# A change to a kernel

A Trainium2 kernel in raw Bass. Each change is traced through the code before it is run; then its result is given, and at the end why.

## The inputs

The reference program's inputs, by name, type and shape:

~~~text
x: float32 [32, 128, 128]
ctx_768: float32 [32, 77, 96]
g_xattn: float32 [1]
g_ffn: float32 [1]
L0_xattn_norm_g: float32 [128]
L0_xattn_norm_b: float32 [128]
L0_xattn_tnorm_g: float32 [96]
L0_xattn_tnorm_b: float32 [96]
L0_xattn_Wq: float32 [128, 128]
L0_xattn_bq: float32 [128]
L0_xattn_Wk: float32 [96, 128]
L0_xattn_bk: float32 [128]
L0_xattn_Wv: float32 [96, 128]
L0_xattn_bv: float32 [128]
L0_ffn_w_router: float32 [128, 8]
L0_ffn_w1: float32 [8, 128, 128]
L0_ffn_w2: float32 [8, 128, 128]
~~~

## The kernel

This version passes the check below. Parts that the changes do not touch are left out, as marked.

~~~python
from contextlib import ExitStack
import concourse.bass as bass
from concourse import mybir
ALU = mybir.AluOpType
ACT = mybir.ActivationFunctionType
AX = mybir.AxisListType
F32 = mybir.dt.float32
F32R = mybir.dt.float32r
U32 = mybir.dt.uint32
G = 4
CH = 4
SPLITS = 2
SLOTS = 4
EPS = 1e-5
def landed(s, par, dmas=1):
    return dmas * (8 * (s - par) + 16)
def at(steps, n, name):
# ... lines 18 to 25 stand in the diff
    (1, "s1a2"), (1, "s1b2"),
]
# ... lines 28 to 34 stand in the diff
MAXP = ["hi", "lo"]
POST = ["recip", "scaled", "x1", "stats", "moments", "normed"]
# ... lines 37 to 39 left out
def flamingo_kernel(nc, x, ctx, g_xattn, g_ffn, norm_g, norm_b, tnorm_g, tnorm_b,
                    Wq, bq, Wk, bk, Wv, bv, w_router, w1, w2, out):
    B, T, D = x.shape
    N, L = ctx.shape[1:]
    E = w_router.shape[1]
    H = 16
    HD = D // H
    S = B // G
    GT = G * T
    NP = N + 1
    J = CH
# ... lines 51 to 57 stand in the diff
    VT = 2 * VC
    SCALE = float(HD) ** -0.5
    GATE_CUTS = (0, 2, 5, E)
    assert T == 128 and D == 128 and S % 2 == 0 and S >= 6 and E == 8
# ... lines 62 to 64 left out
    gates_dram = nc.dram_tensor("gates_scratch", [2, E, G, T], F32, kind="Internal").ap()
    with ExitStack() as stack:
        def sb(name, shape, dt=F32):
            return stack.enter_context(nc.sbuf_tensor(name, shape, dt))
        def sem(name):
            return stack.enter_context(nc.semaphore(name))
        def sems(name, n):
            return [sem(f"{name}{i}") for i in range(n)]
# ... lines 73 to 78 stand in the diff
        wq = sb("wq", [D, D])
        wk = sb("wk", [L, D])
        wv = sb("wv", [L + 1, D])
        wr = sb("wr", [D, E])
        w1_in = sb("w1_in", [D, E, D])
        w2_in = sb("w2_in", [D, E, D])
        w1_hi = sb("w1_hi", [D, E, D], F32R)
        w1_lo = sb("w1_lo", [D, E, D], F32R)
# ... lines 87 to 93 stand in the diff
        x_sb = sb("x_sb", [T, 2, G, D])
        ctx_sb = sb("ctx_sb", [N, 2, G, L])
        x_res = sb("x_res", [T, 2, G, D])
# ... lines 97 to 103 left out
        xnT = sb("xnT", [D, GT])
# ... lines 105 to 107 left out
        k_hi = sb("k_hi", [D, G, NP], F32R)
        k_lo = sb("k_lo", [D, G, NP], F32R)
        qs = sb("qs", [MR, 2, NC, GT], F32R)
        ks = sb("ks", [MR, 2, NC, J, G * NP], F32R)
        vs = sb("vs", [N, 2, G, H, VT])
# ... lines 113 to 135 left out
        gates = sb("gates", [T, E, G])
        gatesT = sb("gatesT", [G * E, T])
# ... lines 138 to 143 left out
        bank_s2 = [ps("s2_0"), ps("s2_1")]
        bank_h = [ps("h_0"), ps("h_1")]
# ... lines 146 to 152 stand in the diff
        x_in, ctx_in, res_in, first_in = sems("x_in", 2), sems("ctx_in", 2), sems("res_in", 2), sems("first_in", 2)
        ab_ready, ab_taken = sems("ab_ready", 2), sems("ab_taken", 2)
# ... lines 155 to 161 stand in the diff
        p_done, pv_done, o_taken, o_turned = sem("p_done"), sem("pv_done"), sem("o_taken"), sem("o_turned")
        post_d, post_p, late_d = sem("post_d"), sem("post_p"), sem("late_d")
        gate_d, gate_e, gate_p = sem("gate_d"), sem("gate_e"), sem("gate_p")
        g_stored = sems("g_stored", 2)
        g_in = [sems(f"g_in{par}_", len(GATE_CUTS) - 1) for par in range(2)]
        xT_done, hi_k, hi_q, v_done = sem("xT_done"), sem("hi_k"), sem("hi_q"), sem("v_done")
        h_ready, u_done, hs_done, y_done = sem("h_ready"), sem("u_done"), sem("hs_done"), sem("y_done")
# ... lines 169 to 174 stand in the diff
            eng.sem_inc(held_apart, 1)
        def ab(s, name):
            step = s + AB_SHIFT[name]
            k = sum(len(ab_order(t, S)) for t in range(-2, step)) + ab_order(step, S).index(name)
            return k % 2, k // 2 + 1
# ... lines 180 to 185 left out
        def slots(i, par):
# ... lines 187 to 189 left out
            for j in range(SLOTS):
                near = {k: batch(i, j + k) for k in range(-3, 4)}
                nxt = (i + 1, 1 - par) if exists(i + 1) else None
                third = (i + 2, par) if exists(i + 2) else None
                sf, d, pending, experts = ffn_units(i, j)
                ffn = (sf, par ^ d, pending, experts) if exists(sf) else (sf, par ^ d, None, (None,) * 3)
# ... lines 196 to 201 stand in the diff
            return exists(t) and not last(t)
        weigh_banks = [bank_y, bank_c, bank_s2[0], bank_s2[1]]
        @block.sync
        def _(sp):
            def load(s, par):
                sp.dma_start(ctx_sb[:, par], ctx_v[s]).then_inc(first_in[par], 16)
                sp.dma_start(x_sb[:, par], x_v[s]).then_inc(first_in[par], 16)
            def stack_k(s, par):
                if s >= 2:
                    sp.wait_ge(s2_ready, NC * G * (s - 1))
                    apart(sp)
                if s < 2:
                    sp.wait_ge(zeroed[par], 2)
# ... lines 215 to 227 stand in the diff
                src = q_lo if a else q_hi
                for term in ((0, 1), (2,))[a]:
                    r = QROWS * term
                    sp.dma_start(qs[r:r + QROWS, par].bitcast(F32), src[:, :].bitcast(F32))\
                        .then_inc(q_stacked[par], 16)
            def max_rows(s, par, j):
                bank, n = ab(s, f"mT{j}")
                sp.wait_ge(ab_taken[bank], n)
                sp.dma_start(qs[QR:MR, par, :, T * j:T * j + T].bitcast(F32),
                             mT[:, j % 2, :].bitcast(F32)).then_inc(m_in[j], 16)
            def spread_gates(s, par):
                bank, n = ab(s, "gates")
                sp.wait_ge(ab_taken[bank], n)
                sp.dma_start(gates_dram[par].rearrange("e b t -> (e b) t"), gatesT[:, :]).then_inc(g_stored[par], 16)
            def broadcast_gates(s, par, part):
                if part == 0:
                    sp.wait_ge(g_stored[par], landed(s, par))
                e0, e1 = GATE_CUTS[part], GATE_CUTS[part + 1]
                src = gates_dram[par, e0:e1].rearrange("e b t -> (e b t)").rearrange("(o n) -> o n", o=1)
                sp.dma_start(gb[:, par, e0:e1].rearrange("p e n -> p (e n)"),
                             src.broadcast_to([D, (e1 - e0) * GT])).then_inc(g_in[par][part], 16)
# ... lines 249 to 262 stand in the diff
                for i in range(J):
                    r = QR + SPLITS * i
# ... lines 265 to 270 stand in the diff
                        max_rows(*near[2])
                    if j == 1 and spread(i - 1):
                        spread_gates(i - 1, 1 - par)
                        broadcast_gates(i - 1, 1 - par, 0)
                    if j == 2 and spread(i - 1):
                        broadcast_gates(i - 1, 1 - par, 1)
# ... lines 277 to 286 stand in the diff
        @block.tensor
        def _(pe):
            def claim(s, name):
                bank, n = ab(s, name)
                if n > 1:
                    pe.wait_ge(ab_taken[bank], n - 1)
                return bank_ab[bank], ab_ready[bank]
            def transpose_ctx(s):
                pe.wait_ge(norm_d, at(NORM, s, "ctx_normed"))
                p, ready = claim(s, "ctxT")
                for b in range(G):
                    mm = nc.tensor.transpose(p[0:L, N * b:N * b + N], cn[:, b, :], ident[0:N, 0:N])
                mm.then_inc(ready, 1)
            def transpose_x(s):
                pe.wait_ge(norm_d, at(NORM, s, "x_normed"))
                p, ready = claim(s, "xT")
                for b in range(G):
                    mm = nc.tensor.transpose(p[:, T * b:T * b + T], xn[:, b, :], ident[:, :])
                mm.then_inc(ready, 1)
# ... lines 306 to 331 stand in the diff
            def max_turn(s, par, j):
                pe.wait_ge(max_d, at(MAXP, G * s + j, "lo"))
                p, ready = claim(s, f"mT{j}")
# ... lines 335 to 338 left out
            def scoresT(s, par, j, c):
# ... lines 340 to 347 left out
                for i in range(J):
                    mm = nc.tensor.matmul(p[0:N, T * i:T * i + T], ks[:, par, c, i, NP * j:NP * j + N],
                                          qs[:, par, c, T * j:T * j + T], start=True, stop=True)
                mm.then_inc(s2_ready, 1)
            def values(s, par, j, c):
                n = G * s + j
                m = NC * n + c
                if c == 0:
# ... lines 356 to 363 stand in the diff
                pe.wait_ge(p_done, m + 1)
                r = T * (c // 2)
                for i in range(J):
                    mm = nc.tensor.matmul(bank_c[VT * i:VT * i + VT, r:r + T], vs[:, par, j, NC * i + c, :],
# ... lines 368 to 370 left out
            def turn_heads(s, par, j):
# ... lines 372 to 375 left out
                for r in range(2, 4):
                    mm = nc.tensor.transpose(bank_c[:, T * r:T * r + T], oT[:, T * r - 2 * T:T * r - T], ident[:, :])
                mm.then_inc(o_turned, 1)
            def turn(s, par, j):
                pe.wait_ge(post_d, at(POST, G * s + j, "normed"))
                p, ready = claim(s, f"turn{j}")
                nc.tensor.transpose(p[:, 0:T], xn2[:, :], ident[:, :]).then_inc(ready, 1)
            def route(s, par, j):
                if (s, j) == (0, 0):
                    pe.wait_ge(experts_in, 16 * 3)
                pe.wait_ge(xT_done, G * s + j + 1)
                p, ready = claim(s, f"route{j}")
                nc.tensor.matmul(p[:, 0:E], xT32[:, j % 2, :], wr[:, :], start=True, stop=True).then_inc(ready, 1)
            def gates_turn(s):
                pe.wait_ge(gate_d, at(GATE, s, "gates"))
                p, ready = claim(s, "gates")
                nc.tensor.transpose(p[0:G * E, 0:T], gates[:, :, :].rearrange("t e b -> t (e b)"),
                                    ident[:, :]).then_inc(ready, 1)
            def hidden(s, par, e):
                if (s, e) == (0, 0):
                    pe.wait_ge(experts_made, 3)
                if e == 0:
                    pe.wait_ge(late_d, at(LATE, G * s + G - 1, "x_lo"))
                if last(s) and e >= 2:
                    pe.wait_ge(relu_done, e - 1)
                elif E * s + e >= 2:
                    pe.wait_ge(u_done, E * s + e - 1)
                p = bank_h[e % 2]
# ... lines 404 to 406 left out
            def output(s, par, e):
# ... lines 408 to 410 left out
                for b in range(G):
                    mm = nc.tensor.matmul(bank_y[:, D * b:D * b + D], hs[:, e % 2, T * b:T * b + T], w2s[:, e, :],
                                          start=(e == 0 and b == 0), stop=(e == E - 1), skip_group_check=True)
                mm.then_inc(y_done, 1)
            def output_alone(s, par, e):
# ... lines 416 to 420 left out
                if e in (2, 3):
                    pe.wait_ge(p_done, NC * G * (s + 1))
# ... lines 423 to 425 left out
                for b in range(G):
                    mm = nc.tensor.matmul(p[:, D * b:D * b + D], hs[:, e % 2, T * b:T * b + T], w2s[:, e, :],
# ... lines 428 to 436 stand in the diff
                    if near[-2]:
                        turn(*near[-2])
                    output_of = output_alone if last(sf) else output
# ... lines 440 to 461 left out
                    if j == 1 and nxt:
                        project_values(nxt[0])
                    if near[2]:
                        max_turn(*near[2])
# ... lines 466 to 480 stand in the diff
                        scores(*near[3], 0)
                    if near[1]:
# ... lines 483 to 488 left out
                        values(*near[0], 1)
                    if j == 2 and third:
# ... lines 491 to 496 stand in the diff
            def evacuate_xT(s):
                bank, n = ab(s, "xT")
                act.wait_ge(ab_ready[bank], n)
                nc.scalar.activation(xnT[:, :], bank_ab[bank][:, :], ACT.Identity, bias=col(NB_),
                                     scale=col(NG)).then_inc(ab_taken[bank], 1)
# ... lines 502 to 506 left out
            def max_store(s, par, j):
                bank, k = ab(s, f"mT{j}")
                act.wait_ge(ab_ready[bank], k)
                if j >= 2:
                    act.wait_ge(m_in[j - 2], 16 * s + 16)
                elif s > 0:
                    act.wait_ge(m_in[j + 2], 16 * s)
                nc.scalar.activation(mT[:, j % 2, :], bank_ab[bank][0:SPLITS * H, 0:T],
                                     ACT.Copy).then_inc(ab_taken[bank], 1)
            def gate_rows(s):
                bank, k = ab(s, "gates")
                act.wait_ge(ab_ready[bank], k)
                nc.scalar.activation(gatesT[:, :], bank_ab[bank][0:G * E, 0:T], ACT.Copy).then_inc(ab_taken[bank], 1)
            def evacuate_k(s, par):
# ... lines 521 to 527 stand in the diff
                                     ACT.Identity, bias=col(BK)).then_inc(hi_k, 1)
# ... lines 529 to 544 stand in the diff
                    nc.scalar.activation(vs[:, par].rearrange("n b (m o) k -> n o (b m) k", o=2)[:, odd, :, k:k + HD],
                                         bank_ab[bank][0:N, :].rearrange("n (m o d) -> n o m d", o=2, d=HD)[:, odd],
                                         ACT.Copy, scale=col(GX, N)).then_inc(done, 1)
            def evacuate_heads(s, par, j):
                act.wait_ge(pv_done, NC * (G * s + j) + NC)
                nc.scalar.activation(oT[:, :], bank_c[:, 0:2 * T], ACT.Copy).then_inc(o_taken, 1)
# ... lines 551 to 569 left out
            def relu_square(s, e):
# ... lines 571 to 573 left out
                nc.scalar.activation(u[:, e % 2, :], bank_h[e % 2][:, :], ACT.Relu).then_inc(relu_done, 1)
                act.wait_ge(relu_done, e + 1)
                act.wait_ge(y_done, n - 1)
                nc.scalar.activation(hs[:, e % 2, :], u[:, e % 2, :], ACT.Square).then_inc(hs_done, 1)
            def gate_exp(s):
# ... lines 579 to 593 stand in the diff
                    squared = relu_square if last(sf) else square
                    if near[-1]:
# ... lines 596 to 609 left out
                        exponent(*near[0], 2)
# ... lines 611 to 631 stand in the diff
            def stats(s, par):
                if s >= 2:
                    dve.wait_ge(ctx_in[par], landed(s - 2, par))
                else:
                    dve.wait_ge(first_in[par], 32)
                for b in range(G):
                    ins = nc.vector.bn_stats(c_st[:, b, :], ctx_sb[:, par, b, :])
                ins.then_inc(stats_d, 1)
                yield
                if s >= 2:
                    dve.wait_ge(x_in[par], landed(s - 2, par))
                for b in range(G):
                    ins = nc.vector.bn_stats(x_st[:, b, :], x_sb[:, par, b, :])
                ins.then_inc(stats_d, 1)
                yield
                dve.wait_ge(stats_d, at(STATS, s, "x_stats"))
                apart(dve)
                for b in range(G):
                    ins = nc.vector.bn_aggr(c_mv[:, b, :], c_st[:, b, :])
                ins.then_inc(stats_d, 1)
                for b in range(G):
                    ins = nc.vector.bn_aggr(x_mv[:, b, :], x_st[:, b, :])
                ins.then_inc(stats_d, 1)
                yield
            def normalise_ctx(s, par):
                dve.wait_ge(norm_p, at(NORM_P, s, "crstd"))
                for b in range(G):
                    ins = nc.vector.tensor_scalar(cn[:, b, :], ctx_sb[:, par, b, :], c_mv[:, b, 0:1],
                                                  nrm[0:N, 1, b:b + 1], ALU.subtract, ALU.mult)
                    if b == G - 1:
                        ins.then_inc(norm_d, 1)
                    if b % 2:
                        yield
            def normalise_x(s, par):
                dve.wait_ge(norm_p, at(NORM_P, s, "rstd"))
                for b in range(G):
                    ins = nc.vector.tensor_scalar(xn[:, b, :], x_sb[:, par, b, :], x_mv[:, b, 0:1],
                                                  nrm[:, 3, b:b + 1], ALU.subtract, ALU.mult)
                    if b == G - 1:
                        ins.then_inc(norm_d, 1)
                    if b % 2:
                        yield
            def low_keys(s, par):
# ... lines 675 to 681 stand in the diff
                                               op1=ALU.subtract).then_inc(ab_taken[bank], 1)
# ... lines 683 to 693 stand in the diff
                    bank, k = ab(s, f"s1{u}{j}")
                    dve.wait_ge(ab_ready[bank], k)
                    nc.vector.tensor_reduce(negm[:, :, c],
                                            bank_ab[bank][:, 0:J * NP].rearrange("t (i n) -> t i n", n=NP)[:, :, 0:N],
                                            AX.X, ALU.max, negate=True).then_inc(ab_taken[bank], 1)
# ... lines 699 to 819 left out
            def finish(s, par):
                dve.wait_ge(y_done, E * s + E)
                if s >= 2:
                    dve.wait_ge(stored[par], landed(s - 2, par))
                nc.vector.tensor_tensor(y_out[:, par].rearrange("t b d -> t (b d)"),
                                        x1[:, par].rearrange("t b d -> t (b d)"), bank_y[:, :],
                                        ALU.add).then_inc(y_added, 1)
            def chained(*stages):
                for stage in stages:
                    yield from stage
            def take(stage, count=1):
                for _ in range(count):
# ... lines 832 to 849 stand in the diff
                nc.vector.tensor_copy(w1_hi[:, :, :], w1_in[:, :, :]).then_inc(experts_made, 1)
                dve.wait_ge(tanh_done, 1)
                nc.vector.tensor_scalar(w2s[:, :, :], w2_in[:, :, :], col(GF), None, ALU.mult)\
# ... lines 853 to 856 left out
            def step(i, par):
                for j, near, nxt, third, ffn in slots(i, par):
                    sf, pf, pending, e = ffn
# ... lines 860 to 862 left out
                    post = attended(*near[-1]) if near[-1] else none
# ... lines 864 to 893 stand in the diff
                    if e[0] is not None:
                        gated_or_weighed(sf, pf, e[0])
                    take(gating)
                    take(post)
                    take(top_scores)
# ... lines 899 to 912 left out
                    take(prepare)
                    take(gating)
                    take(prepare)
# ... lines 916 to 921 stand in the diff
            def norm_rstd(s, which):
# ... lines 923 to 926 left out
                nc.gpsimd.tensor_scalar(nrm[0:n, k, :], mv[:, :, 1], scale, eps, ALU.mult, ALU.add).then_inc(norm_p, 1)
# ... lines 928 to 940 left out
            def load(s, par):
                pool.wait_ge(norm_d, at(NORM, s - 2, "x_normed"))
                apart(pool)
                pool.dma_start(ctx_sb[:, par], ctx_v[s]).then_inc(ctx_in[par], 16)
                pool.dma_start(x_sb[:, par], x_v[s]).then_inc(x_in[par], 16)
# ... lines 946 to 950 left out
            def stack_low_k(s, par):
                if s >= 2:
                    pool.wait_ge(s2_ready, NC * G * (s - 1))
                    apart(pool)
                if s < 2:
                    pool.wait_ge(zeroed[par], 2)
                bank, n = ab(s, "k")
                pool.wait_ge(ab_taken[bank], n)
                apart(pool)
                for i in range(J):
                    r = QROWS + HD * i
# ... lines 962 to 975 stand in the diff
                                    pattern=[[-1, 128]], channel_multiplier=1).then_inc(const_made, 1)
# ... lines 977 to 1017 stand in the diff
        "L0_xattn_bv", "L0_ffn_w_router", "L0_ffn_w1", "L0_ffn_w2"]
# ... lines 1019 to 1033 left out
~~~

## The check

Each version is built for the chip and then run in the instruction-level simulator with its race detector on. The run must end, and the outputs must be finite and agree with the reference within bounds. A version can fail by a data race, a semaphore race, a deadlock, NaN or inf, wrong values, a read of memory that it has not written, or a refusal by the build. The simulator fills memory that was never written with NaN and refuses most reads of bytes that still belong to an earlier tile. The race detector takes semaphore waits and drains, with what follows from them, as order. Queue order serves between TensorE's matmuls and transposes, except in the row-tile case below; on another engine it does not order a compute instruction's write after an earlier compute instruction's read, whatever the distance. It also counts as data races, when nothing orders them, two engines on one PSUM bank and 32-partition quadrant, reads included; two matmuls from different row tiles of one tiling mode into one bank and quadrant; and two Pool instructions in which different Q7 cores both read or both write the same 16 partitions, the cores being counted from each operand's start partition. A wait on an engine's compute instruction covers its earlier compute instructions. Most reads of SBUF or PSUM bytes last written under another tensor's name are refused, padding included.

## Change 1, to the kernel above

~~~diff
--- before.py
+++ after.py
@@ -18,8 +18,8 @@
     return len(steps) * n + steps.index(name) + 1
 AB_USES = [
     (-1, "turn2"), (0, "s1c2"), (-1, "route2"), (0, "s1d2"), (0, "mT2"), (0, "s1a3"), (0, "s1b3"),
-    (-1, "turn3"), (0, "s1c3"), (-1, "route3"), (0, "s1d3"), (1, "v"), (0, "mT3"), (-1, "gates"),
-    (1, "s1a0"), (1, "s1b0"),
+    (-1, "turn3"), (0, "s1c3"), (-1, "route3"), (0, "s1d3"), (1, "v"), (0, "mT3"),
+    (1, "s1a0"), (1, "s1b0"), (-1, "gates"),
     (0, "turn0"), (1, "s1c0"), (0, "route0"), (1, "s1d0"), (1, "mT0"), (2, "ctxT"), (1, "s1a1"),
     (1, "s1b1"), (2, "xT"),
     (0, "turn1"), (1, "s1c1"), (0, "route1"), (1, "s1d1"), (2, "k"), (1, "mT1"), (2, "q"),
@@ -28,7 +28,7 @@
 AB_SHIFT = {name: -shift for shift, name in AB_USES}
 def ab_order(step, tiles):
     return [name for shift, name in AB_USES
-            if 0 <= step + shift < tiles and (name, step + shift) != ("gates", tiles - 1)]
+            if 0 <= step + shift < tiles and (name, step + shift) not in (("gates", tiles - 1), ("q", 0), ("q", 1))]
 STATS = ["ctx_stats", "x_stats", "ctx_moments", "x_moments"]
 NORM = ["ctx_normed", "x_normed"]
 NORM_P = ["cvar_eps", "crstd", "var_eps", "rstd"]
@@ -51,7 +51,7 @@
     QROWS = J * HD
     QR = 3 * QROWS
     Q_DMAS = 3
-    K_HI_DMAS, K_LO_DMAS = 2 * J, J
+    K_HI_DMAS, K_LO_DMAS, K_SHARED = 2 * J, J, 2
     MR = QR + SPLITS * J
     NC = H // CH
     VC = 2 * HD
@@ -73,6 +73,8 @@
         ident = sb("ident", [128, 128])
         ones = sb("ones", [SPLITS, G * NP])
         neg_half = sb("neg_half", [128, G])
+        bq_rows = sb("bq_rows", [QR, NC])
+        wq_rows = sb("wq_rows", [D, NC, QR])
         iota = sb("iota", [128, G, E])
         wq_in = sb("wq_in", [D, D])
         wk_in = sb("wk_in", [L, D])
@@ -87,7 +89,7 @@
         w2s = sb("w2s", [D, E, D])
         vec = sb("vec", [128, 10])
         CONSTS, ONES, WEIGHTS = 11, 3, 3
-        HW_WEIGHTS, POOL_WEIGHTS = 12, 6
+        HW_WEIGHTS = 18
         NG, NB_, BQ, BK, TG, TB, GX, GF, BQS = range(9)
         def col(i, n=128):
             return vec[0:n, i:i + 1]
@@ -146,7 +148,7 @@
         bank_y = ps("y")
         bank_c = ps("c")
         bank_ab = [ps("ab_0"), ps("ab_1")]
-        w_in, w_in_pool, experts_in = sem("w_in"), sem("w_in_pool"), sem("experts_in")
+        w_in, experts_in = sem("w_in"), sem("experts_in")
         const_made = sem("const_made")
         w_made, experts_made = sem("w_made"), sem("experts_made")
         tanh_done = sem("tanh_done")
@@ -155,7 +157,7 @@
         stats_d, norm_d, norm_p = sem("stats_d"), sem("norm_d"), sem("norm_p")
         zeroed, padded = sems("zeroed", 2), sem("padded")
         q_stacked, k_stacked, k_lo_stacked = sems("q_stacked", 2), sems("k_stacked", 2), sems("k_lo_stacked", 2)
-        ones_made, ones_in, v_ones = sem("ones_made"), sems("ones_in", 2), sem("v_ones")
+        ones_made, ones_in, v_ones = sem("ones_made"), sems("ones_in", 2), sems("v_ones", 2)
         max_d = sem("max_d")
         m_in = sems("m_in", G)
         s2_ready = sem("s2_ready")
@@ -169,6 +171,8 @@
         y_added = sem("y_added")
         relu_done, y_weighed, den_inverted = sem("relu_done"), sem("y_weighed"), sem("den_inverted")
         stored = sems("stored", 2)
+        bias_turned, bias_in = sem("bias_turned"), sem("bias_in")
+        q_rows, q_rows_hi, q_rows_made = sem("q_rows"), sem("q_rows_hi"), sem("q_rows_made")
         held_apart = sem("held_apart")
         block = stack.enter_context(nc.Block())
         def apart(eng):
@@ -196,6 +200,20 @@
                 yield j, near, nxt, third, ffn
         def exists(t):
             return 0 <= t < S
+        def clear_values(eng, engine, par):
+            engine.memset(vs[:, par], 0.0).then_inc(v_ones[par], 1)
+            eng.wait_ge(v_ones[par], 1)
+            for odd in range(2):
+                k = VC * odd + HD
+                engine.memset(vs[:, par].rearrange("n b (m o) k -> n o (b m) k", o=2)[:, odd, :, k:k + 1],
+                              1.0).then_inc(v_ones[par], 1)
+        def k_hi_landed(s, par):
+            return landed(s, par, K_HI_DMAS) - 16 * K_SHARED
+        def k_lo_landed(s, par):
+            return landed(s, par, K_LO_DMAS) + 16 * K_SHARED
+        def q_landed(s, par):
+            return landed(s - 2, par, Q_DMAS)
+        q_banks = [bank_h[0], bank_h[1], bank_y, bank_c]
         def last(t):
             return t == S - 1
         def spread(t):
@@ -215,13 +233,15 @@
                 sp.wait_ge(hi_k, s + 1)
                 for term in (0, 2):
                     for i in range(J):
+                        if s < 2 and term == 2 and i < K_SHARED:
+                            continue
                         r = QROWS * term + HD * i
                         sp.dma_start(ks[r:r + HD, par, :, i, :].bitcast(F32),
                                      k_hi[QROWS * i:QROWS * i + QROWS].rearrange("p b n -> p (b n)").bitcast(F32))\
                             .then_inc(k_stacked[par], 16)
             def stack_q(s, par, a):
                 if a == 0:
-                    sp.wait_ge(hi_q, s + 1)
+                    sp.wait_ge(hi_q, s - 1)
                 else:
                     bank, n = ab(s, "q")
                     sp.wait_ge(ab_taken[bank], n)
@@ -249,14 +269,16 @@
             load(0, 0)
             for dst, src in ((wk_in[:, :], Wk), (col(TG, L), tnorm_g.rearrange("(n o) -> n o", o=1)),
                              (col(TB, L), tnorm_b.rearrange("(n o) -> n o", o=1)),
+                             (wq_in[:, :], Wq),
                              *((vec[QROWS * i:QROWS * i + QROWS, BK:BK + 1],
                                 bk[QROWS * i:QROWS * i + QROWS].rearrange("(g d o) -> d g o", d=HD, o=1))
-                               for i in range(J)),
-                             (wq_in[:, :], Wq), (wv[0:L, :], Wv),
-                             (wv[L:L + 1, :], bv.rearrange("(o n) -> o n", o=1))):
+                               for i in range(J))):
                 with nc.allow_non_contiguous_dma(reason="short vectors"):
                     sp.dma_start(dst, src).then_inc(w_in, 16)
             load(1, 1)
+            for dst, src in ((w1_in[:, :, :], w1.rearrange("e c d -> c e d")),
+                             (w2_in[:, :, :], w2.rearrange("e d c -> d e c")), (wr[:, :], w_router)):
+                sp.dma_start(dst, src).then_inc(experts_in, 16)
             def unit_rows(par):
                 sp.wait_ge(zeroed[par], 2)
                 sp.wait_ge(ones_made, 1)
@@ -265,6 +287,7 @@
                     sp.dma_start(ks[r:r + SPLITS, par, :, i, :].bitcast(F32),
                                  ones[:, :].rearrange("p (o n) -> p o n", o=1).broadcast_to([SPLITS, NC, G * NP]))\
                         .then_inc(ones_in[par], 16)
+            unit_rows(0)
             def step(i, par):
                 for j, near, nxt, third, ffn in slots(i, par):
                     if near[2]:
@@ -277,10 +300,11 @@
                         broadcast_gates(i - 1, 1 - par, 2)
                     if j == 3 and third:
                         stack_k(i + 2, par)
-                        stack_q(i + 2, par, 0)
-                        stack_q(i + 2, par, 1)
-                        if i < 0:
-                            unit_rows(par)
+                        if i >= 0:
+                            stack_q(i + 2, par, 0)
+                            stack_q(i + 2, par, 1)
+                        if i == -2:
+                            unit_rows(1)
             steps(step)
             for par in range(2):
                 sp.wait_ge(stored[par], 16 * (S // 2))
@@ -306,26 +330,52 @@
             def project_keys(s):
                 bank, n = ab(s, "ctxT")
                 pe.wait_ge(ab_taken[bank], n)
+                if s == 0:
+                    pe.wait_ge(w_made, 1)
                 p, ready = claim(s, "k")
                 nc.tensor.matmul(p[:, 0:G * N], wk[:, :], cnT[0:L, :], start=True, stop=True).then_inc(ready, 1)
             def project_queries(s):
                 bank, n = ab(s, "xT")
                 pe.wait_ge(ab_taken[bank], n)
+                if s == 2:
+                    pe.wait_ge(w_made, 6)
                 p, ready = claim(s, "q")
                 nc.tensor.matmul(p[:, :], wq[:, :], xnT[:, :], start=True, stop=True).then_inc(ready, 1)
+            def project_query_rows(s):
+                bank, n = ab(s, "xT")
+                pe.wait_ge(ab_taken[bank], n)
+                if s == 0:
+                    pe.wait_ge(w_made, 5)
+                    for term in range(3):
+                        for c in range(NC):
+                            r = QROWS * term
+                            mm = nc.tensor.matmul(bank_s2[0][r:r + QROWS, c:c + 1],
+                                                  ident[:, :].rearrange("p (m g) -> p g m", g=NC)[:, c, :], col(BQS),
+                                                  start=True, stop=True)
+                    mm.then_inc(bias_turned, 1)
+                for c in range(NC):
+                    if s > 0:
+                        pe.wait_ge(q_rows_made, NC * (s - 1) + c + 1)
+                    nc.tensor.matmul(q_banks[c][0:QR, :], wq_rows[:, c, :], xnT[:, :],
+                                     start=True, stop=True).then_inc(q_rows, 1)
             def project_values(s):
+                if s == 0:
+                    pe.wait_ge(w_in, 16 * HW_WEIGHTS)
                 p, ready = claim(s, "v")
                 for b in range(G):
                     mm = nc.tensor.matmul(p[0:N, D * b:D * b + D], cnT[:, N * b:N * b + N], wv[:, :],
                                           start=True, stop=True)
                 mm.then_inc(ready, 1)
             def stacked(s, par):
-                pe.wait_ge(k_stacked[par], landed(s, par, K_HI_DMAS))
-                pe.wait_ge(k_lo_stacked[par], landed(s, par, K_LO_DMAS))
-                pe.wait_ge(q_stacked[par], landed(s, par, Q_DMAS))
+                pe.wait_ge(k_stacked[par], k_hi_landed(s, par))
+                pe.wait_ge(k_lo_stacked[par], k_lo_landed(s, par))
+                if s >= 2:
+                    pe.wait_ge(q_stacked[par], q_landed(s, par))
             def scores(s, par, j, c):
                 if j == 0 and c == 0:
                     stacked(s, par)
+                if j == 0 and s < 2:
+                    pe.wait_ge(q_rows_made, NC * s + c + 1)
                 p, ready = claim(s, f"s1{'abcd'[c]}{j}")
                 nc.tensor.matmul(p[:, 0:J * NP].rearrange("t (i n) -> t i n", n=NP), qs[0:QR, par, c, T * j:T * j + T],
                                  ks[0:QR, par, c, :, NP * j:NP * j + NP], start=True, stop=True).then_inc(ready, 1)
@@ -356,8 +406,10 @@
                     bank, k = ab(s, "v")
                     pe.wait_ge(v_done, s + 1)
                     pe.wait_ge(ab_taken[bank], k)
+                    if s < 2 and j == 0:
+                        pe.wait_ge(v_ones[par], ONES)
                     if n == 0:
-                        pe.wait_ge(v_ones, ONES)
+                        pe.wait_ge(q_rows_made, 2 * NC)
                     if n > 0:
                         pe.wait_ge(o_taken, n)
                         pe.wait_ge(post_d, at(POST, n - 1, "scaled"))
@@ -428,9 +480,6 @@
                                           start=True, stop=True)
                 mm.then_inc(y_done, 1)
             pe.wait_ge(const_made, CONSTS)
-            pe.wait_ge(w_made, WEIGHTS)
-            pe.wait_ge(w_in, 16 * HW_WEIGHTS)
-            pe.wait_ge(w_in_pool, 16 * POOL_WEIGHTS)
             def step(i, par):
                 for j, near, nxt, third, ffn in slots(i, par):
                     sf, pf, pending, e = ffn
@@ -466,15 +515,13 @@
                     if near[0]:
                         values(*near[0], 0)
                     if j == 3 and third:
-                        project_queries(third[0])
+                        (project_queries if i >= 0 else project_query_rows)(third[0])
                     if e[2] is not None:
                         hidden(sf, pf, e[2])
                     if near[0]:
                         scoresT(*near[0], 3)
                     if e[0] is not None:
                         output_of(sf, pf, e[0])
-                    if j == 1 and spread(i - 1):
-                        gates_turn(i - 1)
                     if j == 2 and third:
                         transpose_ctx(third[0])
                     if near[3]:
@@ -491,6 +538,8 @@
                         transpose_x(third[0])
                     if near[0]:
                         values(*near[0], 2)
+                    if j == 1 and spread(i - 1):
+                        gates_turn(i - 1)
             steps(step)
         @block.scalar
         def _(act):
@@ -521,7 +570,9 @@
                 bank, n = ab(s, "k")
                 act.wait_ge(ab_ready[bank], n)
                 if s > 0:
-                    act.wait_ge(k_stacked[1 - par], landed(s - 1, 1 - par, K_HI_DMAS))
+                    act.wait_ge(k_stacked[1 - par], k_hi_landed(s - 1, 1 - par))
+                    if s <= 2:
+                        act.wait_ge(k_lo_stacked[1 - par], k_lo_landed(s - 1, 1 - par))
                 else:
                     act.wait_ge(padded, 1)
                 nc.scalar.activation(k_hi[:, :, 0:N], bank_ab[bank][:, 0:G * N].rearrange("p (b n) -> p b n", n=N),
@@ -529,16 +580,25 @@
             def evacuate_q(s, par):
                 bank, n = ab(s, "q")
                 act.wait_ge(ab_ready[bank], n)
-                if s > 0:
-                    act.wait_ge(q_stacked[1 - par], landed(s - 1, 1 - par, Q_DMAS))
+                if s > 2:
+                    act.wait_ge(q_stacked[1 - par], q_landed(s - 1, 1 - par))
                 nc.scalar.activation(q_hi[:, :], bank_ab[bank][:, :], ACT.Identity,
                                      bias=col(BQS)).then_inc(hi_q, 1)
+            def split_query_rows(s, par):
+                if s == 0:
+                    act.wait_ge(bias_turned, 1)
+                    nc.scalar.activation(bq_rows[:, :], bank_s2[0][0:QR, 0:NC], ACT.Copy).then_inc(bias_in, 1)
+                    act.wait_ge(bias_in, 1)
+                for c in range(NC):
+                    act.wait_ge(q_rows, NC * s + c + 1)
+                    nc.scalar.activation(qs[0:QR, par, c, :], q_banks[c][0:QR, :], ACT.Identity,
+                                         bias=bq_rows[:, c:c + 1]).then_inc(q_rows_hi, 1)
             def evacuate_v(s, par):
                 bank, n = ab(s, "v")
                 if s >= 2:
                     act.wait_ge(pv_done, NC * G * (s - 1))
                 else:
-                    act.wait_ge(v_ones, ONES)
+                    act.wait_ge(v_ones[par], ONES)
                 act.wait_ge(ab_ready[bank], n)
                 for odd, done in enumerate((v_done, ab_taken[bank])):
                     k = VC * odd
@@ -579,15 +639,19 @@
                 act.wait_ge(gate_d, at(GATE, s, "diff"))
                 nc.scalar.activation(gt[:, 1, :], gt[:, 0, :], ACT.Exp).then_inc(gate_e, 1)
                 nc.scalar.activation(gt[:, 2, :], gt[:, 0, :], ACT.Exp, scale=0.5).then_inc(gate_e, 1)
-            for dst, src in ((col(NG), norm_g.rearrange("(n o) -> n o", o=1)),
-                             (col(NB_), norm_b.rearrange("(n o) -> n o", o=1))):
+            for dst, src in ((col(GX), g_xattn.rearrange("(n o) -> n o", o=1).broadcast_to([128, 1])),
+                             (col(GF), g_ffn.rearrange("(n o) -> n o", o=1).broadcast_to([128, 1])),
+                             (col(NG), norm_g.rearrange("(n o) -> n o", o=1)),
+                             (col(NB_), norm_b.rearrange("(n o) -> n o", o=1)),
+                             *((vec[QROWS * i:QROWS * i + QROWS, BQ:BQ + 1],
+                                bq[QROWS * i:QROWS * i + QROWS].rearrange("(g d o) -> d g o", d=HD, o=1))
+                               for i in range(J)),
+                             (wv[0:L, :], Wv), (wv[L:L + 1, :], bv.rearrange("(o n) -> o n", o=1))):
                 with nc.allow_non_contiguous_dma(reason="short vectors"):
                     act.dma_start(dst, src).then_inc(w_in, 16)
             act.wait_ge(w_in, 16 * HW_WEIGHTS)
-            act.wait_ge(w_in_pool, 16 * POOL_WEIGHTS)
             nc.scalar.activation(vec[:, GX:GX + 2], vec[:, GX:GX + 2], ACT.Tanh).then_inc(tanh_done, 1)
             act.wait_ge(tanh_done, 1)
-            act.wait_ge(w_made, WEIGHTS)
             def step(i, par):
                 for j, near, nxt, third, ffn in slots(i, par):
                     sf, pf, pending, e = ffn
@@ -611,21 +675,21 @@
                     if e[1] is not None:
                         squared(sf, e[1])
                     if j == 3 and third:
-                        evacuate_q(*third)
+                        (evacuate_q if i >= 0 else split_query_rows)(*third)
                     if j == 2 and third:
                         evacuate_ctxT(third[0])
                     if near[0]:
                         exponent(*near[0], 3)
                     if e[2] is not None:
                         squared(sf, e[2])
-                    if j == 1 and spread(i - 1):
-                        gate_rows(i - 1)
                     if j == 2 and third:
                         evacuate_xT(third[0])
                     if near[-1]:
                         evacuate_turned(*near[-1])
                     if near[1]:
                         exponent(*near[1], 0)
+                    if j == 1 and spread(i - 1):
+                        gate_rows(i - 1)
             steps(step)
         @block.vector
         def _(dve):
@@ -675,7 +739,7 @@
                 bank, n = ab(s, "k")
                 dve.wait_ge(hi_k, s + 1)
                 if s > 0:
-                    dve.wait_ge(k_lo_stacked[1 - par], landed(s - 1, 1 - par, K_LO_DMAS))
+                    dve.wait_ge(k_lo_stacked[1 - par], k_lo_landed(s - 1, 1 - par))
                 nc.vector.scalar_tensor_tensor(out=k_lo[:, :, 0:N],
                                                in0=bank_ab[bank][:, 0:G * N].rearrange("p (b n) -> p b n", n=N),
                                                scalar=col(BK), in1=k_hi[:, :, 0:N].bitcast(F32), op0=ALU.add,
@@ -683,11 +747,19 @@
                 yield
             def low_queries(s, par):
                 bank, n = ab(s, "q")
-                dve.wait_ge(hi_q, s + 1)
+                dve.wait_ge(hi_q, s - 1)
                 nc.vector.scalar_tensor_tensor(out=q_lo[:, :], in0=bank_ab[bank][:, :], scalar=col(BQS),
                                                in1=q_hi[:, :].bitcast(F32), op0=ALU.add,
                                                op1=ALU.subtract).then_inc(ab_taken[bank], 1)
                 yield
+            def low_query_rows(s, par):
+                r = 2 * QROWS
+                for c in range(NC):
+                    dve.wait_ge(q_rows_hi, NC * s + c + 1)
+                    nc.vector.scalar_tensor_tensor(out=qs[r:QR, par, c, :], in0=q_banks[c][r:QR, :],
+                                                   scalar=bq_rows[r:QR, c:c + 1], in1=qs[r:QR, par, c, :].bitcast(F32),
+                                                   op0=ALU.add, op1=ALU.subtract).then_inc(q_rows_made, 1)
+                    yield
             def maximum(s, par, j):
                 n = G * s + j
                 for c, u in enumerate("abcd"):
@@ -832,18 +904,24 @@
                     next(stage, None)
             nc.vector.memset(ones[:, :], 1.0).then_inc(ones_made, 1)
             nc.vector.memset(cnT[L:L + 1, :], 1.0).then_inc(ones_made, 1)
-            nc.vector.memset(ks[:, 0, 0:2].bitcast(F32), 0.0).then_inc(zeroed[0], 1)
+            clear_values(dve, nc.vector, 0)
             nc.vector.memset(k_hi[:, :, N:NP].bitcast(F32), 0.0).then_inc(padded, 1)
             nc.vector.memset(k_lo[:, :, N:NP].bitcast(F32), 0.0).then_inc(padded, 1)
             take(stats(0, 0), 3)
+            take(normalise_ctx(0, 0), 3)
             dve.wait_ge(w_in, 16 * HW_WEIGHTS)
             nc.vector.tensor_copy(wk[:, :].rearrange("c (i d g) -> c i d g", i=J, d=HD),
                                   wk_in[:, :].rearrange("c (i g d) -> c i d g", i=J, d=HD)).then_inc(w_made, 1)
+            take(normalise_x(0, 0), 3)
+            for term in range(3):
+                r = QROWS * term
+                nc.vector.tensor_scalar(wq_rows[:, :, r:r + QROWS].rearrange("c g (i d) -> c g i d", i=J),
+                                        wq_in[:, :].rearrange("c (i g d) -> c g i d", i=J, d=HD), SCALE, None,
+                                        ALU.mult).then_inc(w_made, 1)
+            nc.vector.tensor_scalar(col(BQS), col(BQ), SCALE, None, ALU.mult).then_inc(w_made, 1)
             nc.vector.tensor_scalar(wq[:, :].rearrange("c (i d g) -> c i d g", i=J, d=HD),
                                     wq_in[:, :].rearrange("c (i g d) -> c i d g", i=J, d=HD), SCALE, None,
                                     ALU.mult).then_inc(w_made, 1)
-            dve.wait_ge(w_in_pool, 16 * POOL_WEIGHTS)
-            nc.vector.tensor_scalar(col(BQS), col(BQ), SCALE, None, ALU.mult).then_inc(w_made, 1)
             dve.wait_ge(const_made, CONSTS)
             def prepare_experts():
                 dve.wait_ge(experts_in, 16 * 3)
@@ -864,30 +942,41 @@
                     gates_now = j == 1 and exists(i - 1)
                     gating = gate(i - 1) if gates_now else none
                     prepare = none
-                    if j == 0 and third and i > -2:
+                    if j == 0 and third and i >= 0:
                         prepare = stats(*third)
-                    if j == 2 and third:
+                    if j == 2 and third and i >= -1:
                         prepare = chained(normalise_ctx(*third), normalise_x(*third))
                     if j == 3 and third:
-                        prepare = chained(low_keys(*third), low_queries(*third))
-                    if j == 3 and i == -1:
+                        prepare = chained(low_keys(*third), (low_queries if i >= 0 else low_query_rows)(*third))
+                    if (i, j) == (-2, 3):
+                        take(prepare)
+                        nc.vector.memset(ks[:, 1, 0:2].bitcast(F32), 0.0).then_inc(zeroed[1], 1)
+                        moments = stats(1, 1)
+                        for _ in range(3):
+                            take(prepare)
+                            take(moments)
+                        take(prepare, 9)
+                    if (i, j) == (0, 1):
                         prepare_experts()
                     take(top_scores)
                     take(top_scores)
                     take(top_scores)
                     if last(sf) and pending is not None:
                         weighed(sf, pf, pending)
-                    if j == 1 and exists(i - 2) and not last(i - 2):
-                        finish(sf, pf)
                     if near[-2]:
                         routed(*near[-2])
+                    take(gating)
                     take(top_scores)
                     take(post)
+                    take(gating)
                     take(top_scores)
+                    take(gating)
                     take(post)
+                    take(gating)
                     take(top_scores)
                     if near[-2]:
                         low_x(*near[-2])
+                    take(gating)
                     take(gating)
                     take(gating)
                     take(top_scores)
@@ -916,6 +1005,8 @@
                     if near[-1]:
                         normalise2(*near[-1])
                     take(prepare, 9)
+                    if j == 1 and exists(i - 2) and not last(i - 2):
+                        finish(sf, pf)
             steps(step)
         @block.gpsimd
         def _(pool):
@@ -962,14 +1053,15 @@
                     pool.dma_start(ks[r:r + HD, par, :, i, :].bitcast(F32),
                                    k_lo[QROWS * i:QROWS * i + QROWS].rearrange("p b n -> p (b n)").bitcast(F32))\
                         .then_inc(k_lo_stacked[par], 16)
+                for i in range(K_SHARED if s < 2 else 0):
+                    r = 2 * QROWS + HD * i
+                    pool.dma_start(ks[r:r + HD, par, :, i, :].bitcast(F32),
+                                   k_hi[QROWS * i:QROWS * i + QROWS].rearrange("p b n -> p (b n)").bitcast(F32))\
+                        .then_inc(k_lo_stacked[par], 16)
             def store(s, par):
                 pool.wait_ge(y_added, s + 1)
                 apart(pool)
                 pool.dma_start(out_v[s], y_out[:, par]).then_inc(stored[par], 16)
-            def load_experts():
-                for dst, src in ((w1_in[:, :, :], w1.rearrange("e c d -> c e d")),
-                                 (w2_in[:, :, :], w2.rearrange("e d c -> d e c")), (wr[:, :], w_router)):
-                    pool.dma_start(dst, src).then_inc(experts_in, 16)
             nc.gpsimd.memset(ident[:, :], 0.0).then_inc(const_made, 1)
             pool.wait_ge(const_made, 1)
             nc.gpsimd.affine_select(out=ident[:, :], in_=ident[:, :], compare_op=ALU.not_equal, fill=1.0, base=0,
@@ -977,41 +1069,29 @@
             nc.gpsimd.memset(neg_half[:, :], -0.5).then_inc(const_made, 1)
             for e in range(E):
                 nc.gpsimd.memset(iota[:, :, e], float(e)).then_inc(const_made, 1)
-            for dst, src in (*((vec[QROWS * i:QROWS * i + QROWS, BQ:BQ + 1],
-                                bq[QROWS * i:QROWS * i + QROWS].rearrange("(g d o) -> d g o", d=HD, o=1))
-                               for i in range(J)),
-                             (col(GX), g_xattn.rearrange("(n o) -> n o", o=1).broadcast_to([128, 1])),
-                             (col(GF), g_ffn.rearrange("(n o) -> n o", o=1).broadcast_to([128, 1]))):
-                with nc.allow_non_contiguous_dma(reason="short vectors"):
-                    pool.dma_start(dst, src).then_inc(w_in_pool, 16)
+            nc.gpsimd.memset(ks[:, 0, 0:2].bitcast(F32), 0.0).then_inc(zeroed[0], 1)
             nc.gpsimd.memset(ks[:, 0, 2:4].bitcast(F32), 0.0).then_inc(zeroed[0], 1)
-            nc.gpsimd.memset(vs[:, :, :, :, :], 0.0).then_inc(v_ones, 1)
-            pool.wait_ge(v_ones, 1)
-            for odd in range(2):
-                k = VC * odd + HD
-                nc.gpsimd.memset(vs[:, :, :, :, :].rearrange("n p b (m o) k -> n o (p b m) k", o=2)[:, odd, :, k:k + 1],
-                                 1.0).then_inc(v_ones, 1)
             def step(i, par):
                 for j, near, nxt, third, ffn in slots(i, par):
                     if (i, j) == (-1, 0):
-                        nc.gpsimd.memset(ks[:, 1, 0:2].bitcast(F32), 0.0).then_inc(zeroed[1], 1)
                         nc.gpsimd.memset(ks[:, 1, 2:4].bitcast(F32), 0.0).then_inc(zeroed[1], 1)
-                        load_experts()
-                    if j == 2 and third:
+                    if j == (0 if i == -1 else 2) and third:
                         norm_rstd(third[0], "ctx")
                         norm_rstd(third[0], "x")
+                    if (i, j) == (-1, 0):
+                        clear_values(pool, nc.gpsimd, 1)
                     if j == 1 and spread(i - 1):
                         gate_roots(i - 1)
-                    if j == 0 and nxt:
+                    if j == (2 if i == -1 else 0) and nxt:
                         load_rows(*nxt)
                     if near[-1]:
                         rstd(*near[-1])
+                    if j == 3 and third:
+                        stack_low_k(*third)
+                    if j == (3 if i == -1 else 1) and i > -2 and exists(i + 3):
+                        load(i + 3, 1 - par)
                     if j == 1 and exists(i - 2):
                         store(i - 2, par)
-                    if j == 3 and third:
-                        stack_low_k(*third)
-                    if j == 3 and i > -2 and exists(i + 3):
-                        load(i + 3, 1 - par)
             steps(step)
 _INS = ["x", "ctx_768", "g_xattn", "g_ffn", "L0_xattn_norm_g", "L0_xattn_norm_b", "L0_xattn_tnorm_g",
         "L0_xattn_tnorm_b", "L0_xattn_Wq", "L0_xattn_bq", "L0_xattn_Wk", "L0_xattn_bk", "L0_xattn_Wv",
~~~

### Trace

1. The diff in order.
- `AB_USES` puts "gates" after s1a0/s1b0; `ab_order` drops ("q",0) and ("q",1).
- New SBUF `bq_rows`, `wq_rows`; `w_in_pool` merges into `w_in`; `v_ones` becomes two semaphores; new `bias_turned`, `bias_in`, `q_rows`, `q_rows_hi`, `q_rows_made`.
- New `clear_values`, `k_hi_landed`, `k_lo_landed`, `q_landed`, `q_banks`.
- Sync: some k_hi copies skipped for s<2, weight and expert loads moved, `unit_rows(0)` early, `unit_rows(1)` at i=-2.
- PE: `project_query_rows`, start-up waits localised, `gates_turn` last in its slot.
- ACT: `split_query_rows`, other loads, `gate_rows` last.
- DVE: start-up reordered, `low_query_rows`, `gating` spread, `finish` moved to the end of slot 1.
- Pool: shared k copies, memsets moved, loads earlier, store later.

2. Do the `w_in` counts agree? SP issues wk, TG, TB, Wq and four bk, 8 in all. ACT issues GX, GF, NG, NB_, four bq, wv and bv, 10 in all. 18 matches `HW_WEIGHTS = 18`, and every printed wait is for the full 288. `w_made`: wk 1, three `wq_rows` 2 to 4, BQS 5, wq 6, which match the waits for 1, 5 and 6. Constants: 1+1+1+8 = 11 = CONSTS. Closed.

3. Does the gates order fit? In slot 1 the list runs turn3, s1c3, route3, s1d3, v, mT3, s1a0, s1b0, gates. `gates_turn` is now the last PE line of the slot, and `gate_rows` the last ACT line. `ab` derives bank and turn from the list, so the claims fit.

4. Query rows, s=0. QROWS=32, QR=96, NC=4. The bias matmul takes `ident` columns 4m+c; BQS holds head 4i+c, element d at partition 32i+4d+c, and m=8i+d gives that partition. `wq_rows[:, c]` holds columns (i,d) for the same head. The values agree. ACT writes rows 0:96, then DVE replaces 64:96 by the remainder, so the terms are hi, hi, lo, as `stack_q` had them. `low_query_rows` waits `q_rows_hi` before reading the same bank, so the engines do not meet on it. All its operands start at partition 64.

5. Is PSUM reused too early? For s=1, PE waits `NC * (s - 1) + c + 1` on `q_rows_made`, so bank c has been read. `scores` waits the same count for s=0, which covers the ACT read of `bank_s2[0]` before any `scoresT`. The first `values` waits `2 * NC` = 8 before `bank_c`; later PE users of `bank_h` and `bank_y` follow in queue order. Closed.

6. Key counts. `k_hi_landed(0,0)` = 128-32 = 96, six copies; s=2 gives 256-32 = 224, fourteen. `k_lo_landed(0,0)` = 64+32 = 96, six; s=2 gives 128+32 = 160, ten. Overwriting k_hi also waits k_lo for s=1 and 2, which covers the Pool copies that read k_hi. `zeroed[1]` gets one increment from DVE and one from Pool; waits ask for 2. `v_ones[par]` reaches 3 on one engine each. Closed.

7. DVE start-up: does `stats(1, 1)` overwrite moments still being read? `normalise_ctx(0)` waits "crstd", after the Pool read of c_mv. The third `take(moments)` follows `low_query_rows` c=2, whose `q_rows_hi` wait comes after `transpose_x(0)`, which waited "x_normed". That covers the reads of c_mv and x_mv. Closed.

8. Pool order. At i=0, j=1, load(3) waits x_normed(1), made at i=-1, j=2. store(i-2) now follows load and `rstd`, and DVE reaches `finish` without needing that store. No cycle shows.

9. `finish` moves from before `take(post)` to after `take(prepare, 9)`. Which tile does it read? At j=1 the guard `exists(i - 2) and not last(i - 2)` with `finish(sf, pf)`, beside `store(i - 2, par)`, gives sf=i-2 and pf=par. It reads `x1[:, par]`, all four batches.

Who else writes `x1[:, par]` in slot 1? `near = {k: batch(i, j + k)...}` makes `near[-1]` at j=1 batch (i, par, 0). The AB list confirms it: turn0 of tile 0 stands in slot 2, where `near[-2]` is batch 0. `post = attended(*near[-1])`, and POST lists "recip", "scaled", "x1", "stats", "moments", "normed". Tile i has the same parity as tile i-2.

10. Could the x1 step fall after the moved `finish`? `post` is made anew in each slot, and `normalise2(*near[-1])`, which needs the moments, stands before `finish` in that slot. So x1 for (i,0) is formed before it. By hand, i=2, j=1: tile 2 batch 0 goes into x1 parity 0, then `finish(0, 0)` adds `bank_y` of tile 0 to a parity-0 x1 whose batch 0 belongs to tile 2. The old place, before every `take(post)`, read first. i=3 does the same to tile 1 in parity 1, and so on while tile i exists.

The body of `attended` and the declaration of x1 are left out. The index `[:, par]` in `finish` and the same-parity rotation are what the printed lines show; a third x1 buffer would not fit that index.

11. Would this be a race first? The x1 write is followed on DVE by the stats and moments steps and by `normalise2` after Pool's `rstd`; that chain waits for results made from x1, so write and read come out ordered. The Trainium skill's Vector page says that queue drain alone does not make a same-engine read-after-write safe, but semaphore waits stand between here. For the next write, x1 of (i,1) in slot 2, "scaled" precedes it on DVE and has its own `post_d` count after `finish`; the exact wait is left out. The data would be finite and belong to the wrong tile.

12. Weighing: the start-up rewrite closes on its counts and waits. The moved `finish` reads batch 0 of x1 after tile i has replaced tile i-2, on every schedule, since both are in DVE program order. The forecast is finite output that disagrees in batch 0 of the early tiles; a race on x1 is the lesser alternative.

Verdict before the run: it gives wrong values (chance of passing: 10 in 100).

### Result

The version deadlocked.

~~~text
DeadlockException: Deadlock detected!
simulate(): machine quiescent with 9 timeline(s) still parked — deadlock:
  Core 0: DVE waits for an instruction of its own.
  Core 0: DVE is stuck at I-4909 (EventSemaphore, just before kernel.py:797): y_added (Sem167) is 0 and must be >= 1. DVE I-4919 (TensorTensor, kernel.py:896) would add 1, but comes 6 instructions after this wait, on the same engine; 7 more instructions would add to it.
  Core 0: PE is stuck at I-1195 (Matmult, kernel.py:444): ab_taken1 (Sem117) is 47 and must be >= 48. DVE I-4921 (TensorReduce, kernel.py:768) would add 1, but comes 7 instructions after I-4909, where DVE is stuck; 86 more instructions would add to it.
  Core 0: ACT is stuck at I-3609 (Activation, kernel.py:614): ab_ready0 (Sem114) is 49 and must be >= 50. PE I-1198 (Matmult, kernel.py:434) would add 1, but comes 2 instructions after I-1195, where PE is stuck; 85 more instructions would add to it.
  Core 0: SP is stuck at I-158 (DMACopy, kernel.py:261): ab_taken1 (Sem117) is 47 and must be >= 49. ACT I-3615 (Activation, kernel.py:568) would add 1, but comes 4 instructions after I-3609, where ACT is stuck; 86 more instructions would add to it.
  Core 0: PL is stuck at I-6283 (EventSemaphore, just before kernel.py:1026): post_d (Sem145) is 50 and must be >= 53. DVE I-4910 (TensorTensor, kernel.py:797) would ad
~~~

## Trying a fix

Step 10 found the misplaced `finish`. A left-out wait, likely guarding x1, shows it as deadlock: DVE's I-4909 (line 797) needs y_added 1, still 0, while its own I-4919 (line 896), `finish`, adds it six instructions later. Restoring its place before every `take(post)` repairs this.

~~~diff
--- before.py
+++ after.py
@@ -964,4 +964,6 @@
                     if last(sf) and pending is not None:
                         weighed(sf, pf, pending)
+                    if j == 1 and exists(i - 2) and not last(i - 2):
+                        finish(sf, pf)
                     if near[-2]:
                         routed(*near[-2])
@@ -1006,6 +1008,4 @@
                         normalise2(*near[-1])
                     take(prepare, 9)
-                    if j == 1 and exists(i - 2) and not last(i - 2):
-                        finish(sf, pf)
             steps(step)
         @block.gpsimd
~~~

At i=2 `finish(0, 0)` raises `y_added` to 1 before the x1 step waits, and x1 still holds tile 0. PE issues the last `output` as before, so the `y_done` wait adds no cycle. The moved gates, Pool store and loads stay; the start-up already ran through to tile 2. What remains is a race, which the deadlock may have hidden, or a fault at the last tile. Passing is likely. Chance of passing: 85 in 100.

The patched version passed the check.

The pass confirms that with the early `finish` the run no longer stalls and shows no second fault; the two hunks were tested together, and the patched version was not run on a chip. It cures the fault by order and gives up only the later `finish`. The wait's own line is left out, but the message bears out that it guards x1: `post_d` stands at 50 = 6 * 8 + 2, so "recip" and "scaled" of tile 2, batch 0 are done, and I-4910 at line 797, next after the wait, is the third `POST` step, "x1". Between `routed(*near[-2])` and the first `take(post)` the call would also precede x1.

## Why change 1 failed

A wait on a semaphore must not stand ahead of the increment it needs on the same engine; this follows from in-order issue. Before the change, `finish` stood ahead of every `take(post)`, so its increment was already issued when tile i's x1 step waited.

A chip would likely hang too (not run): the Trainium skill's hang page names unsatisfiable semaphore waits as a cause.

The trace in hindsight. Steps 9 and 10 reached the right line and order: `finish` now follows the "x1" step for the same parity. Step 10 then assumed that nothing holds the x1 write back, and step 12 so forecast wrong values "on every schedule". The closing forecast of step 11, finite data of the wrong tile, rests on the same assumption and is false too.

Step 8 had closed with "No cycle shows" after testing only Pool's load and store; it took for granted that DVE gets to `finish`.

Step 11 asked about a race only in the new order. The old order was the place to look. There `finish` reads x1 and a later DVE instruction overwrites it, and the check says that queue order on this engine "does not order a write after an earlier read". The kernel passed, so a semaphore wait or a drain had to order them. The printed `finish` signals only `.then_inc(y_added, 1)`. Pool's `store` waits on it, but in the kernel before the change it comes after `rstd(*near[-1])`, which needs the moments of that same x1, so that route cannot order the write. A wait on `y_added` before x1 was therefore a candidate to check, though not the only one, since a wait on a later DVE compute instruction covers `finish` too. The run shows a DVE wait on `y_added` ahead of `finish`.

To carry over. When a change moves a buffer's last read behind the write that reuses it on one engine, ask what ordered that pair in the passing version. If it was a wait on the reader's own increment, the move gives a deadlock, not stale values.
